# A change to a kernel

A Trainium2 kernel in raw Bass. Each change is traced through the code before it is run; then its result is given, and at the end why.

## The inputs

From the reference program:

~~~python
kernel_name = 'mk_xattn_ffn_d2_seqx_r8_412e62'
~~~

The reference program's inputs, by name, type and shape:

~~~text
x: float32 [8, 128, 256]
ctx_2048: float32 [8, 128, 256]
L0_xattn_encoding: float32 [2, 1, 1, 256, 8]
L0_xattn_Wq: float32 [128, 128]
L0_xattn_bq: float32 [128]
L0_xattn_Wk: float32 [128, 128]
L0_xattn_bk: float32 [128]
L0_xattn_Wv: float32 [128, 128]
L0_xattn_bv: float32 [128]
L0_xattn_Wm: float32 [128, 128]
L0_xattn_bm: float32 [128]
L0_ffn_router_weight: float32 [16, 256]
L0_ffn_e_bias: float32 [16]
L0_ffn_w_up: float32 [16, 256, 128]
L0_ffn_w_down: float32 [16, 128, 256]
L0_ffn_shared_up: float32 [256, 512]
L0_ffn_shared_down: float32 [512, 256]
L1_xattn_Wq: float32 [256, 256]
L1_xattn_Wk: float32 [256, 256]
L1_xattn_Wv: float32 [256, 256]
L1_ffn_W: float32 [256, 256]
L1_ffn_bias: float32 [256]
L1_ffn_rw1: float32 [64, 256]
L1_ffn_rb1: float32 [64]
L1_ffn_rw2: float32 [32, 64]
L1_ffn_rb2: float32 [32]
L1_ffn_A: float32 [16, 16, 256]
L1_ffn_B: float32 [16, 256, 16]
L1_ffn_gates: float32 [16]
~~~

## The kernel

This version passes the check below. Parts that the changes do not touch are left out, as marked.

~~~python
from contextlib import ExitStack
import numpy as np
import concourse.bass as bass
from concourse import mybir
F32 = mybir.dt.float32
BF16 = mybir.dt.bfloat16
I32 = mybir.dt.int32
ALU = mybir.AluOpType
ACT = mybir.ActivationFunctionType
AX_X = mybir.AxisListType.X
P = 128
NB = 8
D = 256
HD = 8
LN_EPS = 1e-5
RMS_EPS = 1e-6
SCALE = HD ** -0.5
TERMS = 6
ROWS = 64
MAX_ROW = 46
VROW = 40
QUADS = 4
# ... lines 23 to 42 left out
    def then(self, ins):
        self.n += 1
        ins.then_inc(self.sem, 1)
        self.eng.wait_ge(self.sem, self.base + self.n)
# ... lines 47 to 51 left out
def build(nc, t, out):
    with ExitStack() as ctx:
# ... lines 54 to 58 left out
        xall = sb("xall", [P, NB, D])
# ... lines 60 to 83 left out
        prob = [sb(f"prob{i}", [P, 2 * 512]) for i in range(3)]
        fill = prob[2][:].bitcast(BF16)[:, 0:4 * D].rearrange("p (t r n) -> p t r n", t=2, r=2)
        vt = [sb(f"vt{i}", [P, 2, 16, VROW]) for i in range(2)]
        pvT = sb("pvT", [P, 512])
        den = sb("den", [P, 32])
        o2 = sb("o2", [P, 2 * P])
        o3 = sb("o3", [P, 2 * P])
# ... lines 91 to 104 left out
        before = sb("before", [P, P], BF16)
# ... lines 106 to 152 left out
        misc_full = sem("misc_full")
        misc_free = sem("misc_free")
        st_full = sem("st_full")
        exp_done = sem("exp_done")
        pv_done = sem("pv_done")
        pv_free = sem("pv_free")
# ... lines 159 to 173 left out
        o3_ready = sem("o3_ready")
# ... lines 175 to 236 left out
        dve_step = sem("dve_step")
# ... lines 238 to 242 left out
        def pv_bank(i):
            return psum[:, 6 + i, :]
# ... lines 245 to 249 left out
        def tile_x(n):
            k = n % IN_DEPTH
            return prob[k // 2][:, (k % 2) * 2 * D:(k % 2 + 1) * 2 * D]
# ... lines 253 to 257 left out
        def tile_w(n, t_):
            at = 2 * (n % 2) + t_
            return f32_of(qstk[0])[:, at * D:(at + 1) * D]
# ... lines 261 to 264 left out
        def k_flat(p):
            return (qkn[:].rearrange("p t n -> p (t n)"), rope_ab[:, 1].rearrange("p t n -> p (t n)"), pvT[:],
                    rope[:].rearrange("p t n -> p (t n)"))[p]
        def k_squares(p):
            return prob[1 + p // 2][:, (p % 2) * 2 * D:(p % 2 + 1) * 2 * D]
# ... lines 270 to 289 left out
        def a_uses(b, spot):
            u = [("max", *x) for x in MAXES[b][spot // 2]] if spot % 2 == 0 else []
            u += [("maxT", *MAXT[b][spot])] if spot in MAXT[b] else []
            u += [("q", b + 3)] if b + 3 < NB and spot == 1 else []
            u += [("k", b + 3)] if b + 3 < NB and spot == 5 else []
            u += [("v+wm", b)] if spot == 9 else []
# ... lines 296 to 298 left out
        def count(uses, steps, flags, b):
            return sum(len(uses(spot, *flags(b))) for spot in range(2 * steps))
# ... lines 301 to 314 left out
        def first_use(start, uses, steps, flags, b):
            if isinstance(b, int):
                return start + sum(count(uses, steps, flags, x) for x in range(b))
            per = count(uses, steps, flags, 1)
            return start + count(uses, steps, flags, 0) - per + per * b
# ... lines 320 to 326 left out
        C_STEPS = 4
# ... lines 328 to 330 left out
        def c_uses(spot, o, m, t, pqk, late):
            u = [("v",)] if m and spot == 0 else []
            u += [("o",)] if o and spot == 4 else []
            u += [("xT",)] if pqk and spot == 5 else []
            u += [("qT",)] if t and spot == 6 else []
            u += [("q",)] if pqk and spot == 7 else []
            u += [D_EARLY[late, spot]] if (late, spot) in D_EARLY else []
# ... lines 338 to 340 left out
        def c_index(flags, use):
            return [x for spot in range(2 * C_STEPS) for x in c_uses(spot, *flags)].index(use)
        C_FIRST = B_END + len(C_PRO)
        def c_base(b):
            return first_use(C_FIRST, c_uses, C_STEPS, c_flags, b)
        C_END = c_base(NB)
# ... lines 347 to 349 left out
        C_KINDS = ([use_[0] for use_ in C_PRO]
                   + [use_[0] for b_ in range(NB) for spot_ in range(2 * C_STEPS) for use_ in c_uses(spot_, *c_flags(b_))]
# ... lines 352 to 354 left out
        def wait_freed(eng, u):
            kind = C_KINDS[u - B_END]
            if kind == "v":
                eng.wait_ge(v_copied, until(("v",), u))
            elif kind == "xT":
                eng.wait_ge(x_copied, until(("xT",), u))
            else:
                eng.wait_ge(misc_free, B_END + until(("q", "qT", "o", "dxT", "dh", "dlg"), u))
# ... lines 363 to 371 left out
        def ones_of(eng, par):
            halves = vt[par][:].rearrange("m a (g t j) r -> m (a g) t j r", g=2, t=2)
            eng.memset(halves[:, :, 0, :, 24:25], 1.0)
            eng.memset(halves[:, :, 1, :, 17:18], 1.0).then_inc(pv_free, 1)
# ... lines 376 to 384 left out
        def _(sp):
# ... lines 386 to 397 left out
            def write_queries(src, par, done):
                for part, (first, n) in enumerate(((0, 3), (3, 2), (5, 1))):
                    sp.dma_start(by_channel(par, 0, first, n), src[:, part:part + 1, :].broadcast_to((P, n, D))
# ... lines 401 to 410 left out
            def first_to_dram():
                src = parts[0]
                sp.wait_ge(hi_done, 1)
                sp.dma_start(by_channel(0, 0, 0, 3), src[:, 0, 0:1, :].broadcast_to((P, 3, D))).then_inc(parts_out[0], 16)
                sp.dma_start(by_channel(0, 1, 0, 4)[:, 0:4:3, :], src[:, 1, 0:1, :].broadcast_to((P, 2, D))
# ... lines 416 to 418 left out
                sp.dma_start(by_channel(0, 0, 3, 2), src[:, 0, 1:2, :].broadcast_to((P, 2, D))).then_inc(parts_out[0], 16)
                sp.dma_start(by_channel(0, 1, 1, 4)[:, 0:4:3, :], src[:, 1, 1:2, :].broadcast_to((P, 2, D))
# ... lines 421 to 463 left out
            sp.dma_start(by_key[:, :, TERMS:8, :].rearrange("b c t n -> c b (t n)"),
                         by_channel(0, 1, TERMS, 2).rearrange("c t n -> c (t n)").unsqueeze(1).broadcast_to((P, NB, 2 * D))
# ... lines 466 to 478 left out
            def keys_c_from_dram(b):
                sp.wait_ge(k_out[b], 48)
                if b >= SETS:
                    sp.wait_ge(st_full, NB * PAIRS + (b - SETS + 1) * C_STEPS)
# ... lines 483 to 536 left out
        def _(pe):
# ... lines 538 to 574 left out
            def pv(b, t):
                pe.wait_ge(exp_done, b * PAIRS + 2 * t + 3)
                if t == 0:
                    pe.wait_ge(pv_free, b + 2)
                    pe.wait_ge(v_taken, b)
                g, low = t // 2, t % 2 == 0
                for mb in range(2):
                    for j in range(4):
                        k, s = 2 * t + j // 2, j % 2
                        last = nc.tensor.matmul(
                            pv_bank(1)[32 * j:32 * j + 32, g * D:(g + 1) * D],
                            vt[b % 2][:, mb, 4 * t + j, 8:40] if low else vt[b % 2][:, mb, 4 * t + j, 0:32],
                            prob[(b * PAIRS + k) % 3][:, (2 * s + mb) * D:(2 * s + mb + 1) * D],
                            start=(low and mb == 0), stop=(not low and mb == 1), skip_group_check=True)
                last.then_inc(pv_done, 1)
# ... lines 590 to 598 left out
            def output(bank):
                return nc.tensor.matmul(bank, wa[:, 5, :], o3[:], start=True, stop=True)
# ... lines 601 to 624 left out
            def a_use(use, bank, u):
# ... lines 626 to 640 left out
                else:
                    if b + 1 < NB:
                        last = values(b + 1, bank[:, 0:D])
                    if b:
                        pe.wait_ge(o3_ready, b)
                        last = output(bank[:, D:2 * D])
                    last.then_inc(misc_full, 1)
            for b in range(NB):
                for spot in range(2 * PAIRS):
                    step = spot // 2
                    if spot % 4 == 3:
                        pv(b, step // 2)
                    elif spot % 2:
# ... lines 654 to 658 left out
                    for use in a_uses(b, spot):
                        a_use(use, misc(A_AT[use]), A_AT[use])
                    if b == NB - 1 and spot in (12, 14):
                        turn_x(spot // 2 - 6)
# ... lines 663 to 677 left out
            def down(c, g):
# ... lines 679 to 685 left out
                for j in range(4):
                    last = nc.tensor.matmul(y_banks(c)[:, j // 2, (j % 2) * D:(j % 2 + 1) * D],
                                            act2[n % 2][:, j * P:(j + 1) * P], wdn[:, NE + g, :],
                                            start=(g == 0 and j % 2 == 0), stop=(g == N_SHARED - 1),
                                            skip_group_check=True)
                if g == N_SHARED - 1:
                    last.then_inc(y_full, 1)
            def logits(b):
                pe.wait_ge(xt_free, b + 1)
                if b == 0:
                    pe.wait_ge(pv_free, NB + 2)
# ... lines 697 to 700 left out
            def rank():
# ... lines 702 to 704 left out
                nc.tensor.matmul(rank_bank[:, 0:P], before[:], h16, start=True, stop=False, skip_group_check=True)
                for s in range(1, NB):
                    nc.tensor.matmul(rank_bank[:, s * NE:P], ones16[:], h16[:, 0:P - s * NE], start=False,
                                     stop=(s == NB - 1), skip_group_check=True)
                for b in range(NB):
                    last = nc.tensor.matmul(rank_bank[:, P:P + NE], ones16[:], hot16[:, b, :], start=(b == 0),
                                            stop=(b == NB - 1), skip_group_check=True)
# ... lines 712 to 742 left out
            pe.wait_ge(o3_ready, NB)
# ... lines 744 to 780 left out
            def c_use(kind, b, par, bank, u):
                if kind == "xT":
                    pe.wait_ge(xn_ready, 2 * NB + b + 1)
                    transposes([xn[par][:, f * P:(f + 1) * P] for f in range(2)], bank)
                elif kind == "q":
                    wait_freed(pe, u - 1)
                    for f in range(2):
                        last = nc.tensor.matmul(bank[:, 0:D], xT1[:, f, :], wc[:, f, 0:D], start=(f == 0), stop=(f == 1))
                    last.then_inc(misc_full, 1)
                elif kind == "qT":
                    transposes([qkn[:, 0, f * P:(f + 1) * P] for f in range(2)], bank)
                elif kind == "v":
                    for f in range(2):
                        last = nc.tensor.matmul(bank[:, 0:D], ctx_all[:, b, f * P:(f + 1) * P], wc[:, f, 2 * D:3 * D],
                                                start=(f == 0), stop=(f == 1))
                    last.then_inc(misc_full, 1)
                else:
                    pe.wait_ge(o3_ready, NB + b + 1)
                    transposes([o3[:, f * P:(f + 1) * P] for f in range(2)], bank)
            def scores_c(b, par, k, first=False):
                if not first:
                    pe.wait_ge(exp_done, NB * PAIRS + b * C_STEPS + k)
                if k % 2 == 0:
                    pe.wait_ge(stack_c[par][k // 2], 32 * (b // SETS + 1))
                for pp in range(2):
                    for ch in range(2):
                        for s in range(2):
                            at, rows = 2 * pp + ch, slice(ROWS * s, ROWS * s + ROWS)
                            last = nc.tensor.matmul(exp_buf(k)[:, s, at * P:(at + 1) * P],
                                                    kstk[par][rows, 2 * k + pp, ch * P:(ch + 1) * P],
                                                    qstk[par][rows, 2 * k + pp, ch * P:(ch + 1) * P],
                                                    start=True, stop=True)
# ... lines 813 to 829 stand in the diff
                if n >= 2:
                    pe.wait_ge(t_done, n - 1)
                for t_ in range(len(tiles_of(n))):
                    for f in range(2):
                        last = nc.tensor.transpose(psum[:, 6 + n % 2, (2 * t_ + f) * P:(2 * t_ + f + 1) * P],
                                                   tile_x(n)[:, (2 * t_ + f) * P:(2 * t_ + f + 1) * P], eye[:])
                last.then_inc(t_full, 1)
            def tile_up(n):
                pe.wait_ge(t_done, n + 1)
                pe.wait_ge(w_done, n + 1)
                if n >= 2:
                    pe.wait_ge(r_done, n - 1)
                for t_ in range(len(tiles_of(n))):
                    for f in range(2):
                        last = nc.tensor.matmul(psum[:, n % 2, t_ * P:(t_ + 1) * P],
                                                tile_w(n, t_)[:, f * P:(f + 1) * P],
                                                tile_xT(n)[:, (2 * t_ + f) * P:(2 * t_ + f + 1) * P],
                                                start=(f == 0), stop=(f == 1))
                last.then_inc(u_full, 1)
            def tile_down(n, experts):
                pe.wait_ge(s_done, n + 1)
                if n >= 2:
                    pe.wait_ge(y_out, n - 1)
                for t_, tile in enumerate(tiles_of(n)):
                    w = wdn[:, bass.ds(experts[tile], 1), :].rearrange("p o d -> p (o d)")
                    last = nc.tensor.matmul(psum[:, 2 + n % 2, t_ * D:(t_ + 1) * D],
                                            act2[n % 2][:, t_ * P:(t_ + 1) * P], w, start=True, stop=True)
                last.then_inc(d_full, 1)
            pe.wait_ge(owner_ready, 1)
            experts = owners_on(mybir.EngineType.PE)
            turn_keys(0)
            turn_keys(1)
# ... lines 862 to 880 left out
            def slot_c(b0, i, shape):
                b = b0 + 2 * i
                o, m, t2, pqk, late = flags = c_flags(shape)
                n = 0
                for spot in range(2 * C_STEPS):
                    step = spot // 2
                    if spot % 2:
                        pv_c(b, b0 % 2, step)
                    elif step < C_STEPS - 1:
# ... lines 890 to 892 left out
                    for kind, *what in c_uses(spot, *flags):
                        u = c_base(b) + n
# ... lines 895 to 902 left out
                        c_use(kind, b + AHEAD[kind], (b0 + AHEAD[kind]) % 2, misc(c_base(b0) + n), u)
# ... lines 904 to 906 left out
            def ring(use):
                u = d_index(use)
                wait_freed(pe, u - 2)
                if use[0] == "o":
                    c_use("o", NB - 1, 1, misc(u), u)
                else:
                    if use[0] != "dxT":
                        wait_freed(pe, u - 1)
                    d_use(*use, misc(u))
            def wide(b):
                if b >= 4:
                    pe.wait_ge(result, b - 3)
                for f in range(2):
                    last = nc.tensor.matmul(psum[:, b % 4, :], xnT[:, f, b * P:(b + 1) * P], wd[:, f, :],
                                            start=(f == 0), stop=(f == 1))
                last.then_inc(wide_done, 1)
            def flip_wxa(b):
                if b >= 2:
                    pe.wait_ge(wt_done, b - 1)
                pe.wait_ge(wxa_done, b + 1)
                for f in range(2):
                    last = nc.tensor.transpose(psum[:, 6 + b % 2, f * P:(f + 1) * P], wxa[b % 4][:, f * P:(f + 1) * P],
                                               eye[:])
                last.then_inc(wt_full, 1)
            def delta(b):
                pe.wait_ge(wt_done, b + 1)
                for f in range(2):
                    last = nc.tensor.matmul(psum[:, b % 4, 0:D], wxaT[b % 2][:, f, :], wb[:, f, :],
                                            start=False, stop=(f == 1), skip_group_check=True)
                last.then_inc(delta_done, 1)
            pe.wait_ge(exp_done, NB * (PAIRS + C_STEPS) + 1)
            wait_freed(pe, C_END - 1)
# ... lines 939 to 945 stand in the diff
            flip_wxa(0)
            ring(("dxT", 5))
            flip_wxa(1)
            delta(0)
            ring(("dxT", 6))
            flip_wxa(2)
            delta(1)
            ring(("dxT", 7))
            ring(("dh", 1))
            flip_wxa(3)
            delta(2)
            delta(3)
            wide(4)
            wide(5)
            ring(("dlg", 1))
            wide(6)
            wide(7)
            flip_wxa(4)
            for b in range(4, NB):
                if b + 1 < NB:
                    flip_wxa(b + 1)
                delta(b)
        @block.scalar
        def _(act):
            def exps(b, k):
                act.wait_ge(st_full, b * PAIRS + k + 1)
                nc.scalar.activation(prob[(b * PAIRS + k) % 3][:], exp_buf(k).rearrange("p a n -> p (a n)"), ACT.Exp,
                                     scale=SCALE).then_inc(exp_done, 1)
            def first_parts(b):
                act.wait_ge(qk_ready, b + 2)
                if b >= 2:
                    act.wait_ge(parts_out[(b - 2) % SETS], parts_count(b - 2))
# ... lines 978 to 981 left out
            def take_values(b):
                u = A_AT["v+wm", b - 1]
                act.wait_ge(misc_full, u + 1)
                if b >= 2:
                    act.wait_ge(pv_done, QUADS * (b - 1))
                nc.scalar.copy(vt[b % 2][:, :, :, 8:16], misc(u)[:, 0:D].rearrange("m (a h d) -> m a h d", a=2, d=HD)
# ... lines 988 to 994 left out
            def zero_rows(first, n):
                act.dma_start(sorted_x[first * P:(first + n) * P, :].rearrange("(t p) d -> p t d", p=P),
                              zero_row[:].unsqueeze(1).broadcast_to((P, n, D))).then_inc(zeros_out, 16)
# ... lines 998 to 1098 left out
            def take_values_c(b, u, bank):
                act.wait_ge(misc_full, u + 1)
                if b >= 2:
                    act.wait_ge(pv_done, NB * QUADS + (b - 1) * C_STEPS)
                nc.scalar.copy(vt[b % 2][:].rearrange("m a h r -> m (a h) r")[:, :, 8:16],
                               bank[:, 0:D].rearrange("m (h d) -> m h d", d=HD)).then_inc(v_copied, 1)
# ... lines 1105 to 1131 left out
            def slot_c(b0, i, shape):
                b = b0 + 2 * i
                o, m, t2, pqk, late = flags = c_flags(shape)
                for k in range(C_STEPS):
                    act.wait_ge(st_full, NB * PAIRS + b * C_STEPS + k + 1)
                    nc.scalar.activation(prob[k % 2][:], exp_buf(k).rearrange("p a n -> p (a n)"), ACT.Exp,
                                         scale=SCALE).then_inc(exp_done, 1)
                    if shape == 6 and k == 3:
                        silu_exp(0, c_base(6) + c_index(flags, ("dh", 0)))
                    if shape == 7 and k == 3:
                        gap_exp(0)
                    if 0 < b < NB - 2 and k == 0:
                        second_parts_c(c_base(b - 1) + c_index(c_flags(b - 1), ("qT",)), b % 2)
                    if t2 and k == 0 and shape:
                        squares(b + 3, c_base(b) - 1, misc(c_base(b) - 1))
                    if m and k == 1:
                        u = c_base(b) + c_index(flags, ("v",))
# ... lines 1149 to 1151 left out
                    if pqk and k == 3:
                        u = c_base(b) + c_index(flags, ("xT",))
                        take_x_c(u, misc(u))
                    if t2 and k == 3:
                        u = c_base(b) + c_index(flags, ("qT",))
# ... lines 1157 to 1173 left out
        def _(pool):
# ... lines 1175 to 1195 left out
            nc.gpsimd.memset(vt[1][:], 0.0).then_inc(init, 1)
# ... lines 1197 to 1199 left out
            def normalize(b):
                nc.gpsimd.tensor_scalar(xn[b % 2][:], xall[:, b, :], nmean[:, b:b + 1], rstd[:, b:b + 1],
                                        ALU.add, ALU.mult).then_inc(xn_ready, 1)
            def divide(b):
                pool.wait_ge(den_ready, b + 1)
                if b:
                    pool.wait_ge(o3_ready, b)
                cells = pvT[:].rearrange("p (g n r) -> p g n r", g=2, r=32)
                o = o2[:].rearrange("p (n g t d) -> p g n t d", g=2, t=2, d=HD)
                by = den[:].rearrange("p (g n t) -> p g n t", g=2, t=2)
                for g in range(2):
                    last = nc.gpsimd.tensor_tensor(
                        o[:, g], cells[:, g, :, 0:2 * HD].rearrange("p n (t d) -> p n t d", d=HD),
                        by[:, g].unsqueeze(3).broadcast_to((P, 8, 2, HD)), ALU.mult)
# ... lines 1214 to 1277 left out
            def add_experts(b):
                pool.wait_ge(gathered[b], 32)
                for k in range(2):
                    steps.then(nc.gpsimd.tensor_scalar(gather_buf(b, k), gather_buf(b, k), weight[:, k, b:b + 1], 1.0,
                                                       ALU.mult, ALU.mult))
# ... lines 1283 to 1292 left out
        def _(dve):
            steps = Steps(dve, dve_step)
            def rsqrt(o, var, scale, eps, n, work=None):
                v, a = work or (rs_v[:, 0:n], rs_a[:, 0:n])
                steps.then(nc.vector.tensor_scalar(v, var, scale * ROOT_GAIN ** 2,
                                                   eps if not isinstance(eps, float) else eps * ROOT_GAIN ** 2,
                                                   ALU.mult, ALU.add))
                steps.then(nc.vector.tensor_scalar(o.bitcast(I32), v.bitcast(I32), -0.5, float(RSQRT_GUESS),
                                                   ALU.mult, ALU.add))
                for gain in (1.0, STEP_GAIN):
                    steps.then(nc.vector.tensor_tensor(a, o, v, ALU.mult))
                    steps.then(nc.vector.tensor_tensor(a, a, o, ALU.mult))
                    steps.then(nc.vector.scalar_tensor_tensor(out=a, in0=a, scalar=-10 / 3 * gain, in1=a,
                                                              op0=ALU.add, op1=ALU.mult))
                    steps.then(nc.vector.scalar_tensor_tensor(out=o, in0=a, scalar=5.0 * gain ** 2, in1=o,
                                                              op0=ALU.add, op1=ALU.mult))
# ... lines 1309 to 1320 left out
            def normalize(b, par):
                nc.vector.tensor_scalar(xn[par][:], xall[:, b, :], mv[:, b, 0:1], rstd[:, b:b + 1] if isinstance(b, int)
                                        else rstd[:, bass.ds(b, 1)], ALU.subtract, ALU.mult).then_inc(xn_ready, 1)
# ... lines 1324 to 1331 left out
            def factors(ten, bank):
                for r in range(2):
                    last = nc.vector.scalar_tensor_tensor(
                        out=rope_ab[:, r, ten, :], in0=bank[:, r * D:(r + 1) * D],
                        scalar=cols[:, 2 * ten + r:2 * ten + r + 1], in1=rope[:, r, :], op0=ALU.add, op1=ALU.mult)
                last.then_inc(misc_free, 1)
            def take_values(par, bank):
                return nc.vector.tensor_copy(vt[par][:, :, :, 8:16],
                                             bank[:, 0:D].rearrange("m (a h d) -> m a h d", a=2, d=HD))
# ... lines 1341 to 1350 left out
            def flip(b):
                dve.wait_ge(pv_done, b * QUADS + QUADS)
                nc.vector.transpose(pvT[:], pv_bank(1)).then_inc(pv_free, 1)
                dve.wait_ge(pv_free, b + 3)
                nc.vector.reciprocal(den[:].rearrange("p (x t) -> p x t", t=2),
                                     pvT[:].rearrange("p (x r) -> p x r", r=32)[:, :, 2 * HD:2 * HD + 2]
                                     ).then_inc(den_ready, 1)
            def flip_back(b):
                dve.wait_ge(o2_ready, b + 1)
                nc.vector.transpose(o3[:], o2[:]).then_inc(o3_ready, 1)
            steps.then(nc.vector.memset(vt[0][:], 0.0))
# ... lines 1362 to 1369 left out
            nc.vector.tensor_copy(fill[:, 1, 0], cols[:, 7:8].broadcast_to((P, D))).then_inc(fill_set, 1)
            dve.wait_ge(rope_in, 16)
            steps.then(nc.vector.tensor_scalar(rope[:, 1, :], rope[:, 1, :], cols[:, 6:7], None, ALU.mult))
            for use in PROLOGUE:
# ... lines 1374 to 1385 left out
                else:
# ... lines 1387 to 1400 left out
                    if (kind, b) == ("q", 1):
                        norm_stats(FIRST, NB - FIRST, 4)
                        normalize(2, 0)
                        nc.vector.tensor_scalar(nmean[:], mv[:, :, 0], -1.0, None, ALU.mult).then_inc(stats_ready, 1)
# ... lines 1405 to 1417 left out
                elif kind == "maxT":
                    if b:
                        dve.wait_ge(mrow_in[use[2]], 16 * b)
                    take_maxT(use[2], bank)
                else:
                    if b + 1 < NB:
                        dve.wait_ge(v_taken, b + 1)
                    if b:
                        add_output(b - 1, bank).then_inc(misc_free, 1)
                    else:
                        nc.vector.drain().then_inc(misc_free, 1)
            for b in range(NB):
                for spot in range(2 * PAIRS):
                    if spot == 1 and b:
                        flip(b - 1)
                    if spot == 6 and b:
                        flip_back(b - 1)
                    for use in a_uses(b, spot):
                        a_use(use, misc(A_AT[use]), A_AT[use])
                    if spot == 2 and b == NB - 1:
                        bn_stats_of(0, 4)
                    if spot == 6 and b == NB - 1:
                        steps.then(bn_stats_of(4, B_EARLY - 4))
                        means(0, B_EARLY)
                        dve.wait_ge(st_full, (NB - 2) * PAIRS)
                        for early in range(2):
                            center_ffn(early)
                    if spot == 9 and b == NB - 1:
                        dve.wait_ge(misc_free, A_AT["v+wm", b] + 1)
                        steps.then(bn_stats_of(B_EARLY, 1))
                        means(B_EARLY, 1)
                        for early in range(2, NB - 1):
# ... lines 1450 to 1457 stand in the diff
            def pick(hot_o, peak, v, groups, n):
                num = rows[:, 3 * NE:3 * NE + n] if n == NE else rows[:, 4 * NE - n:4 * NE]
                num = num.unsqueeze(1).broadcast_to((P, groups, n))
                th = hot_t[:].rearrange("p b e -> p (b e)")[:, 0:groups * n].rearrange("p (b e) -> p b e", e=n)
                low = top_i[:, 0:groups]
                steps.then(nc.vector.tensor_reduce(peak.unsqueeze(2), v, AX_X, ALU.max))
                steps.then(nc.vector.tensor_tensor(th, v, spread(peak, groups, n), ALU.is_equal))
                steps.then(nc.vector.tensor_tensor(th, th, num, ALU.mult))
                steps.then(nc.vector.tensor_reduce(low.unsqueeze(2), th, AX_X, ALU.min))
                steps.then(nc.vector.tensor_tensor(hot_o, num, spread(low, groups, n), ALU.is_equal))
            def drop(v, hot_i):
                steps.then(nc.vector.scalar_tensor_tensor(out=v, in0=hot_i, scalar=-3.0e38, in1=v,
                                                          op0=ALU.mult, op1=ALU.add))
            dve.wait_ge(ffn_in, FFN_IN)
            dve.wait_ge(wm_full, 1)
            xb = xall[:, NB - 1, :]
            steps.then(nc.vector.scalar_tensor_tensor(out=xb, in0=wm_bank, scalar=cb[:], in1=xb, op0=ALU.add, op1=ALU.add))
            steps.then(bn_stats_of(NB - 1, 1))
            means(NB - 1, 1)
            center_ffn(NB - 1)
            roots_ffn(NB - 1, 1)
            dve.wait_ge(lg_full, NB)
            nc.vector.tensor_tensor(sc[:], lg_bank.rearrange("p (b e) -> p b e", e=NE), spread(rstd[:], NB, NE), ALU.mult
                                    ).then_inc(lg_taken, 1)
            nc.vector.tensor_tensor(inv_var[:], rstd[:], rstd[:], ALU.mult)
            dve.wait_ge(sig_ready, 1)
            steps.then(nc.vector.tensor_scalar(sc[:], sc[:], 1.0, None, ALU.add))
            steps.then(nc.vector.reciprocal(sc[:], sc[:]))
            steps.then(nc.vector.tensor_tensor(sel_s[:], sc[:], rows[:, 0:NE].unsqueeze(1).broadcast_to(
                (P, NB, NE)), ALU.add))
            s4 = sel_s[:].rearrange("p b (g e) -> p (b g) e", g=4)
            nc.vector.tensor_tensor(pair_sum[:, :, 0:3], s4[:, :, 0:3], s4[:, :, 1:4], ALU.add)
            nc.vector.tensor_tensor(pair_sum[:, :, 3:5], s4[:, :, 0:2], s4[:, :, 2:4], ALU.add)
            steps.then(nc.vector.tensor_tensor(pair_sum[:, :, 5:6], s4[:, :, 0:1], s4[:, :, 3:4], ALU.add))
            steps.then(nc.vector.tensor_reduce(gsum[:].rearrange("p b g -> p (b g)").unsqueeze(2),
                                               pair_sum[:], AX_X, ALU.max))
            other = gsum[:].unsqueeze(2).broadcast_to((P, NB, 4, 4))
            own = gsum[:].unsqueeze(3).broadcast_to((P, NB, 4, 4))
            before_me = earlier[:].unsqueeze(1).broadcast_to((P, NB, 4, 4))
# ... lines 1497 to 1499 left out
            steps.then(nc.vector.tensor_tensor(beats[:, 1], beats[:, 1], before_me, ALU.mult))
            steps.then(nc.vector.tensor_tensor(beats[:, 0], beats[:, 0], beats[:, 1], ALU.add))
            steps.then(nc.vector.tensor_reduce(gsum[:].rearrange("p b g -> p (b g)").unsqueeze(2),
                                               beats[:, 0].rearrange("p b g j -> p (b g) j"), AX_X, ALU.add))
            steps.then(nc.vector.tensor_scalar(gsum[:], gsum[:], 2.0, None, ALU.is_lt))
            steps.then(nc.vector.tensor_tensor(
                s4, s4, spread(gsum[:].rearrange("p b g -> p (b g)"), NB * 4, 4), ALU.mult))
# ... lines 1507 to 1519 left out
            steps.then(nc.vector.scalar_tensor_tensor(
                out=hot_t[:], in0=page_end[:, 0:NE].unsqueeze(1).broadcast_to((P, NB, NE)), scalar=float(P),
                in1=ahead, op0=ALU.mult, op1=ALU.add))
            steps.then(nc.vector.tensor_tensor(picked[:], hot_all[:], hot_t[:].unsqueeze(1).broadcast_to(per),
                                               ALU.mult))
            steps.then(nc.vector.tensor_reduce(slot_f[:].unsqueeze(2),
                                               picked[:].rearrange("p k b e -> p (k b) e"), AX_X, ALU.add))
            nc.vector.tensor_copy(slots[:], slot_f[:]).then_inc(slots_ready, 1)
            ends = page_end[0:1, 1:NE + 1].unsqueeze(1).broadcast_to((1, TILES, NE))
            lot = lgT[0:1, 0:TILES * NE].rearrange("p (t e) -> p t e", e=NE)
            steps.then(nc.vector.tensor_tensor(lot, page_no[0:1], ends, ALU.is_ge))
            steps.then(nc.vector.tensor_reduce(owner[0:1, 0, :].unsqueeze(2), lot, AX_X, ALU.add))
# ... lines 1532 to 1534 left out
            def expert_weights():
                per = [P, 2, NB, NE]
                steps.then(nc.vector.tensor_tensor(picked[:], hot_all[:], sc[:].unsqueeze(1).broadcast_to(per),
                                                   ALU.mult))
                steps.then(nc.vector.tensor_reduce(weight[:].rearrange("p k b -> p (k b)").unsqueeze(2),
# ... lines 1540 to 1542 left out
                steps.then(nc.vector.reciprocal(top[1][:], top[0][:]))
                steps.then(nc.vector.tensor_tensor(top[1][:], top[1][:], inv_var[:], ALU.mult))
                steps.then(nc.vector.tensor_tensor(weight[:], weight[:], top[1][:].unsqueeze(1).broadcast_to((P, 2, NB)),
                                                   ALU.mult))
            dve.wait_ge(w2_in, 16 * 6)
            steps.then(nc.vector.tensor_scalar(nrb1[:, 1:2], nrb1[:, 0:1], -1.0, None, ALU.mult))
            def add_shared(c):
                dve.wait_ge(y_full, c + 1)
                for j in range(4):
                    b = 4 * c + j
                    last = nc.vector.scalar_tensor_tensor(
                        out=xall[:, b, :], in0=y_banks(c)[:, j // 2, (j % 2) * D:(j % 2 + 1) * D],
                        scalar=inv_var[:, b:b + 1], in1=xall[:, b, :], op0=ALU.mult, op1=ALU.add)
# ... lines 1556 to 1564 left out
            def add_experts(first, n):
                for b in range(first, first + n):
                    dve.wait_ge(gathered[b], 32)
                for k in range(2):
                    for b in range(first, first + n):
                        last = nc.vector.scalar_tensor_tensor(
                            out=xall[:, b, :], in0=gather_buf(b, k), scalar=weight[:, k, b:b + 1], in1=xall[:, b, :],
                            op0=ALU.mult, op1=ALU.add)
                    steps.then(last)
            def attend_norm(first, n):
# ... lines 1575 to 1582 left out
                if first > 3:
                    nc.vector.tensor_scalar(nmean[:, first:first + 1], mv[:, first:first + 1, 0], -1.0, None, ALU.mult
                                            ).then_inc(mean_ready, 1)
                steps.then(nc.vector.tensor_scalar(eps_v[:, first:first + n], mv[:, first:first + n, 1],
                                                   RMS_EPS * ROOT_GAIN ** 2, RMS_EPS * LN_EPS * ROOT_GAIN ** 2,
                                                   ALU.mult, ALU.add))
            def center(b, par):
                nc.vector.tensor_scalar(xn[par][:], xall[:, b, :], mv[:, b, 0:1], None, ALU.subtract
                                        ).then_inc(xn_ready, 1)
            def heads(v):
                return v.rearrange("n (h d) -> n h d", d=HD)
            def reduce_keys(p):
                dve.wait_ge(k_squared, p + 1)
                return nc.vector.tensor_reduce(rope_ab[:, 0, 1, 64 * p:64 * p + 64].unsqueeze(2), heads(k_squares(p)),
                                               AX_X, ALU.add)
            def scale_keys(p):
                dve.wait_ge(k_raw, p + 1)
                nc.vector.tensor_tensor(heads(k_flat(p)), heads(k_flat(p)), rope_ab[:, 0, 0, 64 * p:64 * p + 64
                                        ].unsqueeze(2).broadcast_to((P, 64, HD)), ALU.mult).then_inc(k_scaled, 1)
            def rest_keys(p):
                dve.wait_ge(k_hi, p + 1)
                if p:
                    dve.wait_ge(k_lo, p)
                nc.vector.tensor_tensor(qk_rest[:], psum[:, 4 + p % 2, :].rearrange("p (t n) -> p t n", t=2),
                                        k_parts(p)[:, :, 0, :], ALU.subtract).then_inc(k_rest, 1)
            def c_use(kind, par, bank, b):
                if kind == "q":
                    dve.wait_ge(sq_done, b + 1)
                    steps.then(nc.vector.tensor_reduce(ss[:, 0:32].unsqueeze(2), heads(sq[:, 0:D]), AX_X, ALU.add))
                    rsqrt(rs[:, 0:32], ss[:, 0:32], 1.0 / HD, eps_v[:, b:b + 1], 32)
                    nc.vector.tensor_tensor(heads(qkn[:, 0]), heads(bank[:, 0:D]),
                                            rs[:, 0:32].unsqueeze(2).broadcast_to((P, 32, HD)), ALU.mult
                                            ).then_inc(misc_free, 1)
                elif kind == "qT":
                    dve.wait_ge(hi_done, NB + b + 1)
                    dve.wait_ge(lo_done, NB + b)
                    if b == 0:
                        dve.wait_ge(k_lo, CTX_PAIRS)
                    nc.vector.tensor_tensor(qk_rest[:, 0, :], bank[:, 0:D], parts[par][:, 0, 0, :], ALU.subtract
# ... lines 1622 to 1639 stand in the diff
                c_use(use[0], use[1] % 2, misc(B_END + n), use[1])
            for p in range(CTX_PAIRS - 1):
                reduce_keys(p)
            steps.then(reduce_keys(CTX_PAIRS - 1))
            rsqrt(rope_ab[:, 0, 0, :], rope_ab[:, 0, 1, :], 1.0 / HD, RMS_EPS, D, (qk[:, 0, :], qk[:, 1, :]))
            for p in range(CTX_PAIRS):
                scale_keys(p)
            for c in range(2):
                add_shared(c)
            dve.wait_ge(y_free, 2)
            expert_weights()
            rest_keys(0)
            for n in range(TILE_PAIRS + 2):
                if n < TILE_PAIRS:
                    take_turned(n)
                if n >= 2:
                    take_tile_y(n - 2)
                if n in (4, 8, 11):
                    rest_keys(n // 4 + n // 11)
            attend_norm(0, 1)
            center(0, 0)
            attend_norm(1, 1)
            center(1, 1)
            c_pro(("q", 0))
            c_pro(("qT", 0))
            attend_norm(2, 1)
            dve.wait_ge(x_copied, 1)
            center(2, 0)
            c_pro(("q", 1))
            c_pro(("qT", 1))
            attend_norm(3, 1)
            dve.wait_ge(x_copied, 2)
# ... lines 1672 to 1676 left out
            def d_use(kind, n, bank):
# ... lines 1678 to 1682 left out
                elif kind == "dh":
# ... lines 1684 to 1686 left out
                    steps.then(nc.vector.reciprocal(eh[:], eh[:]))
                    nc.vector.tensor_tensor(eh[:], eh[:], zh[:], ALU.mult).then_inc(misc_free, 1)
                else:
                    lg = sel_s[:, 0:4, :]
                    h0, h1 = hot[0][:, 0:4, :], hot[1][:, 0:4, :]
                    for q in range(2):
                        row = rows[:, (q + 1) * NE:(q + 2) * NE].unsqueeze(1).broadcast_to((P, 4, NE))
                        src = bank[:, 0:4 * NE].rearrange("p (b e) -> p b e", e=NE) if q == 0 else lg
                        steps.then(nc.vector.tensor_tensor(lg, src, row, ALU.add))
                    pick(h0, top[0][:, 0:4], lg, 4, NE)
                    drop(lg, h0)
                    pick(h1, top[1][:, 0:4], lg, 4, NE)
                    nc.vector.tensor_tensor(top_i[:, 0:4], top[1][:, 0:4], top[0][:, 0:4], ALU.subtract
                                            ).then_inc(gap_done, 1)
                    if n == 0:
                        nc.vector.drain().then_inc(misc_free, 1)
                    else:
                        weights_of(1)
            def weights_of(c):
                h0, h1 = hot[0][:, 0:4, :], hot[1][:, 0:4, :]
                dve.wait_ge(egap_done, c + 1)
                steps.then(nc.vector.tensor_scalar(top[0][:, 0:4], top_i[:, 0:4], 1.0, None, ALU.add))
                steps.then(nc.vector.reciprocal(top[0][:, 0:4], top[0][:, 0:4]))
                steps.then(nc.vector.tensor_tensor(top[1][:, 0:4], top_i[:, 0:4], top[0][:, 0:4], ALU.mult))
                steps.then(nc.vector.tensor_tensor(h0, h0, spread(top[0][:, 0:4], 4, NE), ALU.mult))
                steps.then(nc.vector.tensor_tensor(h1, h1, spread(top[1][:, 0:4], 4, NE), ALU.mult))
                ins = nc.vector.tensor_tensor(comb[:, 4 * c:4 * c + 4, :], h0, h1, ALU.add)
                if c:
                    ins.then_inc(misc_free, 1)
                    wait_freed(dve, d_index(("dlg", 1)))
                else:
                    steps.then(ins)
            def slot_c(b0, i, shape):
                b = b0 + 2 * i
                o, m, t2, pqk, late = flags = c_flags(shape)
                n = 0
# ... lines 1723 to 1730 stand in the diff
                            continue
                        dve.wait_ge(misc_full, c_base(b) + n + 1)
                        if what:
                            d_use(kind, what[0], misc(c_base(b) + n))
                            n += 1
                            continue
                        c_use(kind, (b0 + AHEAD[kind]) % 2, misc(c_base(b0) + n), b + AHEAD[kind])
                        n += 1
                    if spot == 7 and b == 4:
                        norm_stats(0, 4)
                        for early in range(2):
                            normalize(early, early)
                    if spot == 5 and shape == 7:
                        weights_of(0)
            for b in range(NB):
                slot_c(b, 0, b)
            def ring(use):
                u = d_index(use)
                dve.wait_ge(misc_full, u + 1)
                if use[0] == "o":
                    c_use("o", 1, misc(u), NB - 1)
                else:
                    d_use(*use, misc(u))
            def weigh(b):
                dve.wait_ge(wide_done, b + 1)
                if b >= 4:
                    dve.wait_ge(wt_full, b - 3)
                nc.vector.tensor_tensor(wxa[b % 4][:].rearrange("p (e r) -> p e r", e=NE),
                                        psum[:, b % 4, D:2 * D].rearrange("p (e r) -> p e r", e=NE),
                                        spread(comb[:, b, :], NE, D // NE), ALU.mult).then_inc(wxa_done, 1)
            def add_bias(b):
                steps.then(nc.vector.tensor_tensor(xall[:, b, :], xall[:, b, :], rows[:, 4 * NE:4 * NE + D], ALU.add))
            def finish(b):
# ... lines 1764 to 1769 stand in the diff
            norm_stats(4, 4)
            normalize(4, 0)
            normalize(5, 1)
            weigh(1)
            ring(("dxT", 4))
            ring(("dxT", 5))
            weigh(2)
            ring(("dxT", 6))
            weigh(3)
            ring(("dxT", 7))
            for b in range(4):
                add_bias(b)
            finish(0)
            finish(1)
            ring(("dh", 1))
            finish(2)
            finish(3)
            for b in range(4, NB):
                add_bias(b)
            ring(("dlg", 1))
            for b in range(4, NB):
                weigh(b)
            for b in range(4, NB):
                finish(b)
def layouts(inp):
    a = {k: np.asarray(v) for k, v in inp.items()}
    half, p4, s, d = np.meshgrid(np.arange(2), np.arange(4), np.arange(2), np.arange(HD), indexing="ij")
    c0 = (16 * d + 8 * half + 4 * s + p4).ravel()
    c0_rot = (16 * (d ^ 1) + 8 * half + 4 * s + p4).ravel()
    dd = d.ravel()
    k_, s_, d_ = np.meshgrid(np.arange(PAIRS), np.arange(2), np.arange(HD), indexing="ij")
    v0 = (16 * d_ + 8 * (k_ // 4) + 4 * s_ + k_ % 4).ravel()
    j_, g_, e_ = np.meshgrid(np.arange(4), np.arange(4), np.arange(HD), indexing="ij")
# ... lines 1803 to 1810 left out
    enc = a["L0_xattn_encoding"].reshape(2, D, HD)
# ... lines 1812 to 1821 left out
    ch, hf, pm, sm, dm = np.meshgrid(np.arange(2), np.arange(2), np.arange(4), np.arange(2), np.arange(HD), indexing="ij")
    hd = 16 * hf + 4 * (2 * ch + sm) + pm
    q1, kv1 = (HD * hd + dm).ravel(), (2 * (HD * hd + dm)).ravel()
    pr, cv, sv, dv = np.meshgrid(np.arange(PAIRS), np.arange(2), np.arange(2), np.arange(HD), indexing="ij")
    v1 = (2 * (HD * (16 * (pr // 4) + 4 * (2 * cv + sv) + pr % 4) + dv) + 1).ravel()
# ... lines 1827 to 1834 left out
    t = {"wr": blocks(a["L0_ffn_router_weight"].T), "rows": np.broadcast_to(row, (P, row.size)),
# ... lines 1836 to 1851 left out
~~~

## The check

Each version is built for the chip and then run in the instruction-level simulator with its race detector on. The run must end, and the outputs must be finite and agree with the reference within bounds. A version can fail by a data race, a semaphore race, a deadlock, NaN or inf, wrong values, a read of memory that it has not written, or a refusal by the build. The simulator fills memory that was never written with NaN and refuses most reads of bytes that still belong to an earlier tile.

## Change 1, to the kernel above

~~~diff
--- before.py
+++ after.py
@@ -813,17 +813,17 @@
                 last.then_inc(st_full, 1)
             def pv_c(b, par, k):
                 pe.wait_ge(exp_done, NB * PAIRS + b * C_STEPS + k + 2)
-                if k % 2 == 0:
-                    pe.wait_ge(pv_free, NB + 2 * b + k // 2 + 1)
+                if k == 0:
+                    pe.wait_ge(pv_free, NB + b + 1)
                 v = vt[par][:].rearrange("m a h r -> m (a h) r")
                 for pp in range(2):
                     for j in range(4):
                         h = 4 * pp + j
                         at = 4 * (j % 2) + 2 * pp + j // 2
-                        g = 2 * (k % 2) + pp
-                        last = nc.tensor.matmul(pv_bank(k // 2)[32 * j:32 * j + 32, g * P:(g + 1) * P],
-                                                v[:, 8 * k + h, 8:40], prob[k % 2][:, at * P:(at + 1) * P],
-                                                start=True, stop=True)
+                        last = nc.tensor.matmul(pv_bank(b % 2)[32 * j:32 * j + 32, k * P:(k + 1) * P],
+                                                v[:, 8 * k + h, 0:32] if pp else v[:, 8 * k + h, 8:40],
+                                                prob[k % 2][:, at * P:(at + 1) * P],
+                                                start=(pp == 0), stop=(pp == 1), skip_group_check=True)
                 last.then_inc(pv_done, 1)
             def turn(n):
                 pe.wait_ge(tile_in[n % IN_DEPTH], 16 * times_of(n % IN_DEPTH, n + 1, IN_DEPTH))
@@ -939,7 +939,7 @@
             wide(0)
             wide(1)
             ring(("o",))
-            pe.wait_ge(pv_free, 3 * NB + 2)
+            pe.wait_ge(pv_free, 2 * NB + 2)
             wide(2)
             wide(3)
             ring(("dxT", 4))
@@ -1450,8 +1450,6 @@
                             center_ffn(early)
                         roots_ffn(0, NB - 1)
             flip(NB - 1)
-            for i in range(2):
-                nc.vector.memset(vt[i][:, :, :, 16:17], 1.0)
             flip_back(NB - 1)
             def spread(small, big, n):
                 return small.unsqueeze(2).broadcast_to((P, big, n))
@@ -1622,18 +1620,21 @@
                                             ).then_inc(misc_free, 1)
                 else:
                     nc.vector.tensor_tensor(rows_of(b), bank[:, 0:D], rows_of(b), ALU.add).then_inc(misc_free, 1)
-            def divide_c(b, i):
-                dve.wait_ge(pv_done, NB * QUADS + b * C_STEPS + 2 * (i + 1))
-                nc.vector.transpose(pvT[:], pv_bank(i)).then_inc(pv_free, 1)
-                dve.wait_ge(pv_free, NB + 2 * b + i + 3)
+            def divide_c(b):
+                dve.wait_ge(pv_done, NB * QUADS + (b + 1) * C_STEPS)
+                nc.vector.transpose(pvT[:], pv_bank(b % 2)).then_inc(pv_free, 1)
+                dve.wait_ge(pv_free, NB + 2 + b + 1)
                 cells = pvT[:].rearrange("p (x r) -> p x r", r=32)
-                steps.then(nc.vector.reciprocal(den[:, 0:16], cells[:, :, HD]))
-                steps.then(nc.vector.tensor_tensor(
-                    o2[:, i * P:(i + 1) * P].rearrange("p (n g d) -> p g n d", n=4, d=HD),
-                    cells[:, :, 0:HD].rearrange("p (g n) d -> p g n d", g=4),
-                    den[:, 0:16].rearrange("p (g n) -> p g n", g=4).unsqueeze(3).broadcast_to((P, 4, 4, HD)), ALU.mult))
-                if i == 1:
-                    nc.vector.transpose(o3[:], o2[:]).then_inc(o3_ready, 1)
+                steps.then(nc.vector.reciprocal(den[:].rearrange("p (x t) -> p x t", t=2),
+                                                cells[:, :, 2 * HD:2 * HD + 2]))
+                for i in range(2):
+                    last = nc.vector.tensor_tensor(
+                        o2[:, i * P:(i + 1) * P].rearrange("p (n g t d) -> p g n t d", n=4, t=2, d=HD),
+                        cells[:, 8 * i:8 * i + 8, 0:2 * HD].rearrange("p (g n) (t d) -> p g n t d", g=2, d=HD),
+                        den[:, 16 * i:16 * i + 16].rearrange("p (g n t) -> p g n t", g=2, t=2).unsqueeze(4
+                            ).broadcast_to((P, 2, 4, 2, HD)), ALU.mult)
+                steps.then(last)
+                nc.vector.transpose(o3[:], o2[:]).then_inc(o3_ready, 1)
             def c_pro(use):
                 n = C_PRO.index(use)
                 dve.wait_ge(misc_full, B_END + n + 1)
@@ -1723,8 +1724,8 @@
                 for spot in range(2 * C_STEPS):
                     if spot == 6 and b < 3:
                         attend_norm(b + 5, 1)
-                    if spot in (3, 7):
-                        divide_c(b, spot // 7)
+                    if spot == 1 and b:
+                        divide_c(b - 1)
                     for kind, *what in c_uses(spot, *flags):
                         if kind in ("v", "xT"):
                             n += 1
@@ -1764,6 +1765,7 @@
                 dve.wait_ge(delta_done, b + 1)
                 nc.vector.tensor_tensor(xall[:, b, :], psum[:, b % 4, 0:D], xall[:, b, :], ALU.add
                                         ).then_inc(result, 1)
+            divide_c(NB - 1)
             weigh(0)
             ring(("o",))
             wait_freed(dve, d_index(("o",)))
~~~

### Trace

1. The diff, hunk by hunk.
 - `pv_c`: one `pv_free` wait per batch. The output goes to `pv_bank(b % 2)`, columns `k * P`. The two `pp` products accumulate in one cell, with slice `0:32` or `8:40` of `vt`.
 - PE tail: the final `pv_free` wait becomes `2 * NB + 2`.
 - After `flip(NB - 1)`: the memset of `vt[..., 16:17]` goes.
 - `divide_c(b)`: one transpose, one reciprocal over all of `den`, two multiplies into `o2`, one transpose to `o3`.
 - DVE `slot_c`: `divide_c(b - 1)` runs at spot 1 when `b` is nonzero.
 - DVE tail: `divide_c(NB - 1)` before `weigh(0)`.

2. `pv_free` counts. `ones_of` increments once per call for two `vt` buffers, and `flip` once per b. The earlier waits, `pv_free, b + 3` in `flip` and `NB + 2` in `logits`, confirm 10 after `flip(NB - 1)` (NB = 8).
 - `divide_c(b)` adds one and waits for `NB + 2 + b + 1`: 11 for b=0, 15 for b=4, 18 for b=7.
 - PE `pv_c(b, k=0)` waits for `NB + b + 1`: 9 for b=0, 10 for b=1, 11 for b=2, 16 for b=7.
 - The value 11 is the transpose of batch 0, the last reader of bank 6 before b=2 writes it. The value 16 is the transpose of batch 5, which used bank 7.
 - The tail wait of 18 equals `2 * NB + 2`. All counts agree.

3. Does dropping the wait at k=2 expose a bank? All four k of one batch write the same bank, at columns 0, 128, 256 and 384. The wait at k=0 covers the whole bank. DVE reads only after `pv_done` reaches `64 - 32 + (b + 1) * 4`, that is 32 + 4(b+1), when all four steps have completed. PE then works in the other bank. The PSUM collision rule is per bank and quadrant, so banks 6 and 7 do not collide. For b=0 and b=1 both old waits were already met at 10, and banks 6 and 7 were then free from the FFN tiles through `t_done`, which `tile_up` waits for.

4. Accumulation bits. For each k the order is pp=0, j=0..3 with `start`, then pp=1, j=0..3 without. Output j occupies quadrant j.
 - The Trainium skill (PSUM) states that `first_mm` clears the bits of the whole bank on the written quadrants, not the data.
 - Between the start at (pp=0, j) and the add at (pp=1, j), the other starts are in other quadrants. The later k's start clears bits of finished columns only.
 - No partial sum is lost.

5. Which `vt` columns are read? The index is `8 * k + 4 * pp + j`. In the `(g t j)` split of `ones_of`, this is g = k % 2, t = pp, with a = k // 2.
 - t=0 has its one at column 24. Slice `8:40` puts values at 0:8 and the one at position 16.
 - t=1 has its one at column 17. Slice `0:32` puts values at 8:16 and the one at position 17.
 - The rest must be zero. `memset(vt[0][:], 0.0)` and `memset(vt[1][:], 0.0)` write everything, and `take_values_c` writes only 8:16.
 - The removed memset would have put a one at column 16, position 16 of t=1, and spoilt the first denominator. Its removal is required.
 - No printed phase borrows `vt` as scratch; `k_flat`, `k_squares`, `tile_x` and `tile_w` use other buffers.

6. Layout into `o3`. The block transpose gives `pvT[32j + n, (4k + n4) * 32 + r]`.
 - `cells[:, 8 * i:8 * i + 8]` covers k = 2i and 2i + 1. In o2 the column is `i*128 + n4*32 + g*16 + t*8 + d`.
 - The old column was `i*128 + n4*32 + 8*(2*(k % 2) + pp) + d`. These are equal.
 - `den` at `16*i + (g n t)` is 2x + t with x = 8i + 4g + n, which matches the reciprocal's `(x t)` view. Positions 16:18 hold the two denominators, both sums of exponentials. The values come out right.

7. Operand legality of the multiply. The views have four free dimensions: `p g n t d`, shape (P, 2, 4, 2, 8).
 - The Trainium skill (DVE scalar operands) names the tensor-tensor layout `s3s3d3_tt`, three 3-D patterns. Are four dimensions too many?
 - Output: g step 16, n step 32, t step 8, d step 1. Here t and d join into 16 elements of step 1, leaving 3 dimensions.
 - Cells: g and n join (steps 128 and 32), t and d join: 2 dimensions.
 - `den`: g, n and t join into 16 of step 1, then d of step 0: 2 dimensions.
 - Each operand therefore has an equivalent pattern of at most 3 dimensions in the same element order. The Pool `divide` splits the same shape by g, which casts doubt on whether the builder does this folding. The split over i here is just what the folded form needs, as i, g, n would leave 4. The printed lines show no refusal, but this is the riskiest point.

8. DVE hazards. The reciprocal is a step with a wait, so `den` is settled before the multiplies. The i=0 multiply is followed by the waited i=1 multiply; ScalarE and VectorE queues are strict FIFO. `o2` is complete before `o3` is transposed. All reads of `pvT` are finished before the next flip. `pvT` also serves as `k_flat(2)`; the first overwrite moves later, from slot 0 to slot 1, so that read has more room.

9. `o3` reuse. `divide_c(b - 1)` at spot 1 overwrites `o3` that PE transposed for b-2. DVE consumed that "o" in slot b-1 at spot 4, after `misc_full`, so the read had ended. PE's "o" in slot b waits for `o3_ready` of `NB + (b - 1) + 1`, given at spot 1, before DVE's spot 4 use.

10. Does anything deadlock? In slot b DVE waits at spot 1 for `pv_c(b - 1, 3)`, PE spot 7 of slot b-1. Before it PE needs `pv_free` from `divide_c(b - 3)` and "o" from `divide_c(b - 2)`, both earlier on DVE. In slot 7, `weights_of(0)` waits on ACT after k=3; PE spot 4 needs `divide_c(6)`, issued at spot 1. At the tail, `divide_c(7)` needs only `pv_c(7, 3)`; then PE's `wide(0)`, `wide(1)` and `ring(("o",))` proceed, with `o3_ready` reaching 16. No cycle closes.

11. Lost ordering. The old waits at spots 3 and 7 on the current batch's `pv_done` are gone. The printed DVE writes after them are guarded by `misc_full` or their own semaphores, and ACT's `take_values_c` keeps its own `pv_done` wait.

12. Weighing: counts, banks, bits, zero columns and layout all close. The riskiest access is the four-dimensional multiply in `divide_c`, whose t and d dimensions join through `"p (n g t d) -> p g n t d"` and bring each operand to three. A refusal by the build is the main alternative. The forecast is a pass, with that doubt.

Verdict before the run: it passes the check (chance of passing: 62 in 100).

### Result

The version failed with a data race.

~~~text
RaceCondition: Single-core race (core 0)
READ(xall) without proper synchronization with prior op WRITE(xall) which is DVE instruction #580, but this READ is only synchronized with DVE instructions through #579.
Prior Instruction I-5630 : DVE TensorTensor wait:S[misc_full]>=203 out=[dt.float32@xall_set+768:[[2048, 128], [1, 256]]] in=[dt.float32@psum_set+2048:[[4096, 128], [1, 256]], dt.float32@xall_set+768:[[2048, 128], [1, 256]]] op=AluOpType.add  update:S[misc_free]++1
Current Instruction I-5638 : DVE BNStats out=[dt.float32@stats_set+18:[[48, 128], [1, 6]]] in=[dt.float32@xall_set+768:[[2048, 128], [1, 256]]]  update:S[dve_step]++1
~~~

## Trying a fix

The two offsets 768 are xall[:, 3, :] (3 * D). DVE #580, the prior write, adds psum offset 2048 (bank 4) to it and increments misc_free: this is the "o" use for b=3, in slot 4 at spot 4. The current read, BNStats into stats_set+18, is the fourth statistic of norm_stats(0, 4) at slot 4, spot 7. Nothing waits for #580 in between. Moving divide_c away from spot 7 set this off: its steps.then waits there also covered the earlier add. divide_c(3) at spot 1 precedes it. Queue order does not settle the add, so norm_stats needs a completion wait. The tail already has that form, wait_freed(dve, d_index(("o",))), before norm_stats(4, 4); the same wait belongs directly before norm_stats(0, 4). Other printed norm_stats calls keep theirs.

~~~diff
--- before.py
+++ after.py
@@ -1739,4 +1739,5 @@
                         n += 1
                     if spot == 7 and b == 4:
+                        wait_freed(dve, c_base(b) + c_index(flags, ("o",)))
                         norm_stats(0, 4)
                         for early in range(2):
~~~

The wait counts the misc_free increment of the "o" add for b=3, already issued on DVE, so it closes the race without waiting on PE. A likely "qT" increment between them follows the counted one in DVE order, so it should be safe. The index form matches ACT's and the tail's. The main doubt is a second ordering lost with the old spot 3 and 7 waits, such as xn reuse by normalize, or wrong values not yet reached. Chance of passing: 82 in 100.

The patched version passed the check.

The run confirms that waiting for the add's `misc_free` increment closes the reported race and that no second one is reported; the patched version was not run on a chip. The value that `wait_freed` waits for comes from `until`, whose lines are left out, so that it counts this add rests on the run and not on the printed code. The patch cures the fault and keeps the whole change, giving up only VectorE's freedom to start the statistics before the add has completed. "Other printed norm_stats calls keep theirs" is too wide: `norm_stats(FIRST, NB - FIRST, 4)` has no wait of its own in the printed lines.

## Why change 1 failed

The deciding rule, which the message applies, is that a VectorE read after a VectorE write needs a wait or an explicit drain between them; the Trainium skill (VectorE) says that the per-op DRAIN does not make a same-engine read after write safe. Before the change, the division at spot 7 waited for `pv_free` from its own transpose and for `dve_step`, both given by instructions later than the add. That page also measured that one intervening DVE op removes the staleness. Other ops likely lie between here, so harm on a chip is unclear.

The trace in hindsight. Step 11 went wrong. It noted that the waits at spots 3 and 7 were gone, then closed with "The printed DVE writes after them are guarded by `misc_full` or their own semaphores". It asked only about writes, and about `pv_done`. The moved `divide_c` also carried `pv_free` and `dve_step` waits, and the reads at the end of spot 7 were never visited.

The "q" steps could not stand in for those waits. `squares(b + 3, c_base(b) - 1, ...)` shows that slot b-1 holds the "q" use of batch b + 3, so slot 4 would need a batch 8 and has none.

Step 7's doubt over four dimensions did not materialise: the build accepted that multiply. Step 3 misstated the old waits: by `NB + 2 * b + k // 2 + 1` those of b=1 were 11 and 12, so not met at 10; it is the new waits, 9 for b=0 and 10 for b=1, that are met there. That slip had no part in the failure, and the patched version passes with those counts unchanged. Step 12 is wrong that t and d join in each operand: in `den` d has step 0, and it is g, n and t that join, as step 7 has it. That had no part in the failure either.

To carry over. When a block with self-waits (`steps.then`, or a wait on its own increment) is moved, earlier or later, or removed on an engine such as VectorE, list each write of that engine that its waits covered and no longer do, and check that every read of those bytes after the block's old place still has a wait or an explicit drain covering that write.
